# A change to a kernel

A Trainium2 kernel in raw Bass. Each change is traced through the code before it is run; then its result is given, and at the end why.

## The inputs

From the reference program:

~~~python
kernel_name = 'mk_seq_preln_d1_jaxref_r8_be3f04'
_drawn_inputs = setup_inputs
def setup_inputs(seed: int=0):
    np.random.seed(seed)
    _w = jnp.asarray
    def _L0_attn_setup():
        import jax, jax.numpy as jnp
        import numpy as np
        D_INNER, DT_RANK, D_STATE = (256, 64, 16)
        B_SZ, L = (2, 128)
        key = jax.random.key(seed)
        ks = jax.random.split(key, 4)
        x = jax.random.normal(ks[0], (B_SZ, L, D_INNER), dtype=jnp.float32)
        W_xproj = jax.random.normal(ks[1], (DT_RANK + 2 * D_STATE, D_INNER), dtype=jnp.float32) * (1.0 / np.sqrt(D_INNER))
        W_dt = jax.random.normal(ks[2], (D_INNER, DT_RANK), dtype=jnp.float32) * (1.0 / np.sqrt(DT_RANK))
        b_dt = jax.random.normal(ks[3], (D_INNER,), dtype=jnp.float32) * 0.01
        A_log = jnp.log(jnp.broadcast_to(jnp.arange(1, D_STATE + 1, dtype=jnp.float32), (D_INNER, D_STATE)))
        D = jnp.ones((D_INNER,), dtype=jnp.float32)
        return {'x': x, 'W_xproj': W_xproj, 'W_dt': W_dt, 'b_dt': b_dt, 'A_log': A_log, 'D': D}
    _L0_attn_in = _L0_attn_setup()
    def _L0_ffn_setup():
        import jax, jax.numpy as jnp
        import numpy as np
        B, S, D_IN, D_OUT, E = (4, 128, 256, 256, 32)
        MASK_DENSITY = 0.3
        THRESH = 0.5
        key = jax.random.key(seed)
        k_x, k_w, k_m, k_r = jax.random.split(key, 4)
        x = jax.random.normal(k_x, (B, S, D_IN), dtype=jnp.float32)
        bound = np.sqrt(1.0 / D_IN) * np.sqrt(3.0)
        weight = jax.random.uniform(k_w, (D_OUT, D_IN), minval=-bound, maxval=bound, dtype=jnp.float32)
        scale = jnp.ones((D_OUT,), dtype=jnp.float32)
        expert_masks = (jax.random.uniform(k_m, (E, D_OUT, D_IN)) < MASK_DENSITY).astype(jnp.float32)
        router_w = 0.01 * jax.random.normal(k_r, (E, D_IN), dtype=jnp.float32)
        return {'x': x, 'weight': weight, 'scale': scale, 'expert_masks': expert_masks, 'router_w': router_w}
    _L0_ffn_in = _L0_ffn_setup()
    _d = {'L0_attn_x': _L0_attn_in['x'], 'L0_attn_W_xproj': _L0_attn_in['W_xproj'], 'L0_attn_W_dt': _L0_attn_in['W_dt'], 'L0_attn_b_dt': _L0_attn_in['b_dt'], 'L0_attn_A_log': _L0_attn_in['A_log'], 'L0_attn_D': _L0_attn_in['D'], 'L0_ffn_weight': _L0_ffn_in['weight'], 'L0_ffn_scale': _L0_ffn_in['scale'], 'L0_ffn_expert_masks': _L0_ffn_in['expert_masks'], 'L0_ffn_router_w': _L0_ffn_in['router_w']}
    _x0 = _d['L0_attn_x']
    _d['L0_attn_x'] = jax.random.normal(jax.random.fold_in(jax.random.key(seed), 1), (2, 1024, 256), dtype=_x0.dtype)
    del _x0
    return _d
def setup_inputs(seed=0):
    import zlib
    import numpy as np
    out = dict(_drawn_inputs(seed))
    spreads = {'L0_attn_D': (1.0, 0.2), 'L0_ffn_scale': (1.0, 0.2)}
    factors = {'L0_attn_b_dt': 8.0}
    for name, (base, spread) in spreads.items():
        noise = np.random.default_rng([zlib.crc32(name.encode()), seed]).standard_normal(out[name].shape)
        drawn = base * np.exp(spread * noise) if base else spread * noise
        out[name] = jnp.asarray(drawn.astype(out[name].dtype))
    for name, factor in factors.items():
        out[name] = (out[name] * factor).astype(out[name].dtype)
    return out
~~~

## The kernel

This version passes the check below. Parts that the changes do not touch are left out, as marked.

~~~python
import concourse.bass as bass
from concourse import mybir
from contextlib import ExitStack
P = 128
B, L, D = 2, 1024, 256
R, N = 64, 16
E = 32
T = B * L
TB = T // P
LB = L // P
DH = D // P
HC = 512
LH = L // HC
M = 64
TILES = 64
SLOTS = TILES * M
BLOCKS = SLOTS // P
QUADS = TILES // 4
# ... lines 19 to 27 stand in the diff
def selective_scan_then_routed_ternary_ffn(nc, x, w_xproj, w_dt, b_dt, a_log, d_skip,
                                           weight, scale, masks, router_w, consts, out):
    fp32, fp16, bf16 = mybir.dt.float32, mybir.dt.float16, mybir.dt.bfloat16
# ... lines 31 to 36 stand in the diff
            return ctx.enter_context(nc.sbuf_tensor(name, shape, dt))
        def sem(name):
            return ctx.enter_context(nc.semaphore(name))
        cst = sb("cst", [P, C_END])
        ident = cst[:, C_ID:C_ID + P]
# ... lines 42 to 45 left out
        pick = sb("pick", [96, E], bf16)
# ... lines 47 to 49 left out
        rows = sb("rows", [P, TB, ROW])
        delta_and_u = rows[:, :, :].rearrange("p t c -> p (t c)")
        delta = delta_and_u[:, 0:DH * T].rearrange("p (h l) -> p h l", h=DH)
        u = delta_and_u[:, DH * T:2 * DH * T].rearrange("p (h l) -> p h l", h=DH)
        yT = xn[:, :, :].rearrange("p t d -> p (t d)").rearrange("p (b h l) -> p b h l", b=B, h=DH)
        bdt = sb("bdt", [P, DH])
        dsk = sb("dsk", [P, DH])
        xd = sb("xd", [96, L])
        alog = sb("alog", [P, DH, N])
        a_exp = sb("a_exp", [P, DH, N])
        a_neg = sb("a_neg", [P, DH, N])
# ... lines 61 to 63 left out
        rwT = sb("rwT", [P, DH, E])
        rw_part = sb("rw_part", [P, DH, E])
        rw_mid = sb("rw_mid", [P, DH, E])
        w_nat = sb("w_nat", [P, DH, D])
        wqT = sb("wqT", [P, DH, D], fp16)
        rw_nat = wqT[:, :, :].rearrange("p h o -> p (h o)").bitcast(fp32)[0:E, :]
        diag_d = sb("diag_d", [P, DH, P])
        bc3 = sb("bc3", [96, T], bf16)
# ... lines 72 to 76 left out
        rr = sb("rr", [P, TB])
        rt = sb("rt", [P, TB])
# ... lines 79 to 90 stand in the diff
        flat = "p a l -> p (a l)"
        before = prod[:, :, :].rearrange(flat)
        wx_nat = before[0:96, 1024:1024 + D]
        wd_nat = before[:, 1536:1536 + DH * R].rearrange("p (h r) -> p h r", h=DH)
# ... lines 95 to 101 left out
        after = dA[:, :, :].rearrange(flat)
# ... lines 103 to 105 left out
        past = after[0:TILES, 4 * TB * E:4 * TB * E + E]
# ... lines 107 to 116 stand in the diff
        first = sb("first", [P, TB])
        oh = spare[:, 0:TB * E // 2].bitcast(bf16).rearrange("p (t e) -> p t e", t=TB)
        cnt, cnt_t, ntile, incl, base = (spare[:, TB * E // 2 + n * E:TB * E // 2 + (n + 1) * E] for n in range(5))
# ... lines 120 to 122 left out
        te_f = route[0:TILES, 0, L // 2:L // 2 + 1]
# ... lines 124 to 136 stand in the diff
        s_early = sem("early_weights_loaded")
        s_alog = sem("a_log_loaded")
        s_late = sem("late_weights_loaded")
        s_mask = [sem(f"mask_loaded{j}") for j in range(4)]
        s_zero = sem("zeros_ready")
        s_zeroed = sem("sorted_zeroed")
        s_cast = sem("constants_cast")
        s_wq = sem("ternary_ready")
        s_wps = sem("weights_transposed")
        s_wsb = sem("weights_evacuated")
        s_w2 = sem("second_layer_weights_evacuated")
# ... lines 148 to 155 left out
        s_xnps = sem("xn_transposed")
        s_xnsb = sem("xnT_ready")
        s_xd = sem("projected")
        s_low = sem("xd_ready")
        s_bchi = sem("bc_high_ready")
        s_rest = sem("bc_rest_ready")
        s_bcmid = sem("bc_middle_ready")
        s_bclow = sem("bc_low_ready")
        s_bc3 = sem("bc3_ready")
        s_z = sem("z_ready")
        s_abs = sem("abs_ready")
        s_exp = sem("softplus_exp_ready")
        s_soft = sem("log1p_ready")
        s_delta = sem("delta_ready")
        s_u = sem("u_ready")
        s_diag = sem("diag_ready")
        s_pick = sem("pick_ready")
        s_idbf = sem("bf16_identity_ready")
# ... lines 174 to 181 stand in the diff
        s_prod = sem("product_ready")
        s_sum = sem("product_summed")
        s_mps = sem("mask_transposed")
        s_wt = sem("mask_evacuated")
        s_wm = sem("expert_weights_ready")
        s_yT = sem("yT_ready")
# ... lines 188 to 195 left out
        s_logit = sem("logits_ready")
# ... lines 197 to 212 left out
        s_none = sem("no_token_found")
        s_to = sem("to_token_ready")
        s_ysb = sem("tiles_scaled")
        s_fin = sem("block_finished")
# ... lines 217 to 222 left out
        lanes = slice(R, 96)
        PROMPT = 2
# ... lines 225 to 232 stand in the diff
        HIGH_AT = {8: 0, 10: 1}
# ... lines 234 to 237 left out
        def _(sp):
            for q in range(4):
                sp.dma_start(x_sb[:, 4 * q:4 * q + 4, :], x_v[:, q // 2, 4 * (q % 2):4 * (q % 2) + 4, :]).then_inc(s_x[q], 16)
            sp.dma_start(w_nat[:, :, :], weight.rearrange("(h p) i -> p h i", p=P)).then_inc(s_late, 16)
            sp.dma_start(rw_nat[:, :], router_w).then_inc(s_late, 16)
# ... lines 243 to 261 stand in the diff
                if g >= 4:
                    sp.wait_ge(s_tps, 2 * g - 6)
                    sp.wait_ge(s_fin, 4 * g - 12)
                if g == 0:
                    sp.dma_start(xs_sb[:, 0, 0:2, :], xs_v[0, :, 0:2, :]).then_inc(s_xs0, 16)
                    sp.dma_start(xs_sb[:, 0, 2:4, :], xs_v[0, :, 2:4, :]).then_inc(s_xs[0], 16)
                else:
                    sp.dma_start(xs_sb[:, g % 4, :, :], xs_v[g]).then_inc(s_xs[g % 4], 16)
        @block.gpsimd
        def _(pool):
            pool.memset(zero[:, :], 0.0).then_inc(s_zero, 1)
            pool.wait_ge(s_late, 16 * LATE)
            pool.wait_ge(s_cst, 16)
            pool.tensor_scalar(w_neg[:, :, :], w_nat[:, :, :], -0.25, None, ALU.is_lt).then_inc(s_sign, 1)
            pool.tensor_scalar(w_pos[:, :, :], w_nat[:, :, :], 0.25, None, ALU.is_gt).then_inc(s_sign, 1)
            pool.wait_ge(s_sign, 2)
            pool.tensor_tensor(w_nat[:, :, :], w_pos[:, :, :], w_neg[:, :, :], ALU.subtract).then_inc(s_wq, 1)
            for dh in range(DH):
                pool.tensor_scalar(diag_d[:, dh, :], ident, dsk[:, dh:dh + 1], None, ALU.mult).then_inc(s_diag, 1)
            pool.wait_ge(s_rstd, 2)
# ... lines 282 to 293 stand in the diff
                                   ALU.subtract).then_inc(s_rest, 1)
                pool.wait_ge(s_rest, c + 1)
            def bc_subtract_middle(c):
# ... lines 297 to 320 stand in the diff
                if t % LB == 0:
                    pool.wait_ge(s_topw, t // LB + 1)
                if t >= LB and t % 4 == 0:
# ... lines 324 to 335 left out
        def _(act):
# ... lines 337 to 348 left out
            def xnT_out(b, q, src):
                act.wait_ge(s_xnps, DH * LH * b + q + 1)
                dh, c = q % DH, q // DH
                act.activation(xnT[:, dh, b * L + c * HC:b * L + (c + 1) * HC], src, ACT.Copy).then_inc(s_xnsb, 1)
            def low_out(b, c, src):
                act.wait_ge(s_xd, LH * b + c + 1)
# ... lines 355 to 360 stand in the diff
                bias = bdt[:, dh:dh + 1]
                act.wait_ge(s_z, m + 1)
                if m >= 4:
                    act.wait_ge(s_delta, m - 3)
                act.activation(zb[:, m % 4, :], src, ACT.Identity, bias=bias)
                act.activation(soft[:, m % 4, :], src, ACT.Abs, bias=bias).then_inc(s_abs, 1)
                act.wait_ge(s_abs, m + 1)
                act.activation(soft[:, m % 4, :], soft[:, m % 4, :], ACT.Exp, scale=-1.0).then_inc(s_exp, 1)
                act.wait_ge(s_exp, m + 1)
                act.activation(soft[:, m % 4, :], soft[:, m % 4, :], ACT.Ln, bias=1.0).then_inc(s_soft, 1)
            def bc_move(c, part):
                src = (bc_mid, bc_low)[part]
                act.activation(bc3[32 * part:32 * part + 32, L + c * HC:L + (c + 1) * HC], src[lanes, c, :],
                               ACT.Copy).then_inc(s_bc3, 1)
# ... lines 375 to 384 left out
            rstd_guess(2, slice(LB, TB))
            low_out(0, 1, bank[:, 5, :])
            for m in range(2):
# ... lines 388 to 477 stand in the diff
                               ACT.Copy).then_inc(s_x1, 1)
            def apply(t):
                act.activation(xn[:, t, :], x1[:, t, :], ACT.Identity, scale=rstd[:, t:t + 1],
                               bias=shift[:, t:t + 1]).then_inc(s_xn2, 1)
            def high_part(q):
                act.activation(high_low[:, 4 * q:4 * q + 4, 0:D], xn[:, 4 * q:4 * q + 4, :], ACT.Copy).then_inc(s_hi, 1)
            def exp_of(half):
# ... lines 485 to 491 stand in the diff
                y_out(GROUPS - 1, c)
            rstd_guess(3, slice(0, LB))
# ... lines 494 to 529 left out
        def _(dve):
# ... lines 531 to 583 left out
            def delta_u(m):
                b, dh, c = m // 4, m // 2 % DH, m % 2
                cols = slice(b * L + c * HC, b * L + (c + 1) * HC)
                dve.wait_ge(s_soft, m + 1)
                dve.scalar_tensor_tensor(delta[:, dh, cols], zb[:, m % 4, :], 0.0, soft[:, m % 4, :], ALU.max, ALU.add).then_inc(s_delta, 1)
                dve.wait_ge(s_delta, m + 1)
                dve.tensor_tensor(u[:, dh, cols], delta[:, dh, cols], xnT[:, dh, cols], ALU.mult).then_inc(s_u, 1)
# ... lines 591 to 598 left out
            norm_apply(2, slice(LB, TB), s_xn, apply=POOLED)
            dve.wait_ge(s_amul, 1)
            dve.tensor_scalar(a_neg[:, :, :], a_exp[:, :, :], -1.0, None, ALU.mult).then_inc(s_a, 1)
# ... lines 602 to 638 stand in the diff
                    if t % 2 == 0:
                        dve.wait_ge(s_x1, t // 2 + 1)
                    last = dve.bn_stats(st[:, t, :], x1[:, t, :])
# ... lines 642 to 644 left out
                for t in range(half * LB, half * LB + LB):
                    last = dve.bn_aggr(mv[:, t, :], st[:, t, :])
# ... lines 647 to 672 left out
            def scaled(half):
                t = slice(half * LB, (half + 1) * LB)
                dve.tensor_tensor(diff[:, t, :], diff[:, t, :], rstd[:, t].unsqueeze(2).to_broadcast([P, LB, E]),
                                  ALU.mult).then_inc(s_diffs, 1)
            def weights(half):
# ... lines 678 to 681 left out
                dve.tensor_copy(token[:, t], cst[:, C_TOK + half * LB:C_TOK + (half + 1) * LB]).then_inc(s_topw, 1)
            stats(0, 0)
            stats(0, 1)
# ... lines 685 to 693 stand in the diff
            then_next(dve.tensor_scalar(cnt[:, :], upto[:, TB - 1::TB], float(M - 1), None, ALU.add))
            dve.tensor_tensor(where[:, :, :], bank[:, rank_bank, :].rearrange("p (t e) -> p t e", e=E),
                              upto[:, :].rearrange("p (e t) -> p t e", e=E), ALU.add).then_inc(s_inblk, 1)
# ... lines 697 to 719 left out
            for q in range(Q4 // 2, Q4):
                dve.wait_ge(s_hi, q + 1)
                dve.tensor_tensor(high_low[:, 4 * q:4 * q + 4, D:2 * D], xn[:, 4 * q:4 * q + 4, :],
# ... lines 723 to 731 stand in the diff
                here = slice(2 * f, 2 * f + 2)
# ... lines 733 to 750 stand in the diff
                for s in range(8):
                    finish(i * 8 + s, s, i * 16 + 16, sent=i * 64 + 32 * (s // 4))
        @block.tensor
        def _(pe):
# ... lines 755 to 790 left out
            def prepare(k):
                if k in SOFT_AT:
                    m = SOFT_AT[k]
                    pe.wait_ge(s_abs, m)
                    pe.wait_ge(s_low, LH if m < 4 else B * LH)
                    delta_in(m, w_ps)
                if k in PROJECT_AT:
                    c = PROJECT_AT[k]
                    pe.wait_ge(s_abs, 4)
                    pe.wait_ge(s_low, LH + c)
                    project(1, c, w_ps)
# ... lines 802 to 821 stand in the diff
                for ic in range(DH):
                    for oc in range(DH):
                        mm = pe.transpose(mask_ps[:, ic * D + oc * P:ic * D + (oc + 1) * P],
                                          mask_upper[:, j, oc, ic * P:(ic + 1) * P], ident_bf[:, :])
                mm.then_inc(s_mps, 1)
            def skip_and_residual(g, t):
                b, dh = g // DH, g % DH
                cols = yacc[:, t * P:(t + 1) * P]
                pe.matmul(cols, diag_d[:, dh, :], xnT[:, dh, b * L + t * P:b * L + (t + 1) * P],
                          start=False, stop=False, skip_group_check=True)
                pe.matmul(cols, x_sb[:, b * LB + t, dh * P:(dh + 1) * P], ident,
                          start=False, stop=False, skip_group_check=True)
            def sums(k, j, first=False, last=False, apart=False):
                pe.wait_ge(s_prod, k + 1)
                for c in range(LH):
                    mm = pe.matmul(yacc[:, c * HC:(c + 1) * HC], ident, prod[:, j, c * HC:(c + 1) * HC],
                                   start=first, stop=last, skip_group_check=True)
                    if apart and c == 0:
                        mm.then_inc(s_sum, 1)
                mm.then_inc(s_sum, 1)
            for q in range(DH):
                turn_xn(1, q, bank[:, xn_bank[q], :])
            pe.wait_ge(s_abs, 2)
            for q in range(DH, DH * LH):
# ... lines 846 to 914 stand in the diff
                        blk = 2 * r + t
# ... lines 916 to 945 stand in the diff
            pe.wait_ge(s_oh, 2)
# ... lines 947 to 1024 left out
~~~

## The check

Each version is built for the chip and then run in the instruction-level simulator with its race detector on. The run must end, and the outputs must be finite and agree with the reference within bounds. A version can fail by a data race, a semaphore race, a deadlock, NaN or inf, wrong values, a read of memory that it has not written, or a refusal by the build. The simulator fills memory that was never written with NaN and refuses most reads of bytes that still belong to an earlier tile.

## Change 1, to the kernel above

~~~diff
--- before.py
+++ after.py
@@ -19,9 +19,11 @@
 LOADS = QUADS // 2
 ROW = 2 * D + 2
 RING = 4
+POOL_STATES = (2, 5, 8, 11, 14)
 GROUPS = B * DH
 TURNS = GROUPS * N
 MASK_FROM = N + 4
+SPAN = 2 * D + 2 - D
 SKIP = 2 * T
 EPS = 1e-5
 C_ID, C_TRI, C_ONE, C_RE, C_TILE, C_GO, C_TOK, C_END = 0, 128, 256, 384, 416, 480, 992, 1008
@@ -31,6 +33,7 @@
     i32 = mybir.dt.int32
     ALU, ACT, AX = mybir.AluOpType, mybir.ActivationFunctionType, mybir.AxisListType
     xs = nc.dram_tensor("sorted_tokens", (SLOTS, ROW), fp32, kind="Internal").ap()
+    bc_rows = nc.dram_tensor("bc_rows", (B, 2 * N, L), fp32, kind="Internal").ap()
     ctx = ExitStack()
     with ctx:
         def sb(name, shape, dt=fp32):
@@ -79,12 +82,12 @@
         rstd = sb("rstd", [P, TB])
         shift = sb("shift", [P, TB])
         dA = sb("dA", [P, RING, L])
-        route = sb("route", [P, 2, L])
         xs_sb = sb("xs_sb", [P, 4, 4, ROW])
         h_and_prod = xs_sb[:, :, :, :].rearrange("p s t c -> p (s t c)")
         h = h_and_prod[:, 0:RING * L].rearrange("p (a l) -> p a l", a=RING)
         prod = h_and_prod[:, RING * L:2 * RING * L].rearrange("p (a l) -> p a l", a=RING)
-        cb = sb("cb", [P, 2, L])
+        cb = sb("cb", [P, RING, L])
+        route = cb[:, 2:4, :]
         mask_sb = sb("mask_sb", [P, 4, DH, D])
         mask_upper = mask_sb[:, :, :, :].bitcast(bf16).rearrange("p j h (i w) -> p j h i w", w=2)[:, :, :, :, 1]
         wT = sb("wT", [P, E, DH, D], fp16)
@@ -107,10 +110,10 @@
         xsT = xn[:, :, :].rearrange("p t d -> p (t d)")[:, 0:2 * 2 * 4 * 3 * M // 2].bitcast(fp16).rearrange(
             "p (j b q t) -> p j b q t", j=2, b=2, q=4)
         xsT_tiles = xsT.rearrange("p j b q (s t) -> p j (b q) s t", t=M)
-        y_sb = cb[:, :, :].rearrange("p j (q t d) -> p (j q) t d", t=2, d=D)
+        y_sb = cb[:, 0:2, :].rearrange("p j (q t d) -> p (j q) t d", t=2, d=D)
         high_low = rows[:, :, 0:D].bitcast(fp16)
-        x1 = rows[:, :, D:2 * D]
-        top_w, token = rows[:, :, 2 * D], rows[:, :, 2 * D + 1]
+        x1 = rows[:, :, SPAN:SPAN + D]
+        top_w, token = rows[:, :, SPAN - 2], rows[:, :, SPAN - 1]
         mx = sb("mx", [P, TB])
         se = sb("se", [P, TB])
         spare = route[:, 1, L // 2:L]
@@ -124,13 +127,13 @@
         te = sb("te", [1, TILES], i32)
         no_token = sb("no_token", [P, 8])
         to_token = sb("to_token", [P, 8], i32)
-        zero = sb("zero", [P, ROW // 2])
+        zero = sb("zero", [P, SPAN])
         bank = ctx.enter_context(nc.psum_tensor("bank", [P, 8, HC], fp32))
         yacc = bank[:, 0:2, :].rearrange("p c n -> p (c n)")
         b_ps = [bank[:, 4 - 2 * n:6 - 2 * n, :].rearrange("p c n -> p (c n)") for n in range(2)]
-        c_ps = bank[:, 6, :]
         w_ps = bank[:, 7, :]
-        rw_ps, rw_mid_ps = w_ps[:, 0:DH * E], w_ps[:, DH * E:2 * DH * E]
+        r_ps = bank[:, 6, :]
+        rw_ps, rw_mid_ps = r_ps[:, 0:DH * E], r_ps[:, DH * E:2 * DH * E]
         mask_ps = w_ps[:, 0:DH * D // 2].bitcast(bf16)
         s_x = [sem(f"x_loaded{q}") for q in range(4)]
         s_cst = sem("constants_loaded")
@@ -174,8 +177,10 @@
         s_sign = sem("weight_signs_ready")
         s_dve = sem("dve_step")
         s_bready = sem("b_ready")
-        s_cready = sem("c_ready")
-        s_cevac = sem("c_evacuated")
+        s_dump = sem("bc_rows_written")
+        s_c = [sem(f"c_loaded{j}") for j in range(RING)]
+        s_bload = [sem(f"b_loaded{j}") for j in range(2)]
+        s_gbx = sem("bx_ready_from_gpsimd")
         s_da = sem("decay_ready")
         s_bx = sem("bx_ready")
         s_scan = sem("scan_done")
@@ -225,8 +230,21 @@
         POOLED = TB - 4
         Q4 = TB // 4
         x1_bank = (4, 5, 2, 3, 5, 2, 3, 0)
-        logit_bank = (6, 4)
-        upto_bank, rank_bank, te_bank = 6, 4, 1
+        logit_bank = (6, 7)
+        upto_bank, rank_bank, te_bank = 6, 4, 7
+        sign_ps = bank[:, 1, :]
+        pool_turns = [k for k in range(TURNS) if k % N in POOL_STATES]
+        of_pool = [sum(1 for p in pool_turns if p < k) for k in range(TURNS + 1)]
+        of_dve = [k - of_pool[k] for k in range(TURNS + 1)]
+        masks_done = MASK_FROM + E
+        def b_buffer(k):
+            half = of_pool[k] % 2
+            if k < masks_done:
+                return yT[:, 1, half, :]
+            return mask_sb[:, 2 * half:2 * half + 2, :, :].rearrange("p j h i -> p (j h i)")
+        ROUTER_AT, CENTRE_AT, SIGNS_AT = MASK_FROM, MASK_FROM + 2, MASK_FROM + 4
+        LOGITS_AT = {2 * N + 8 + t: t for t in range(LB)}
+        HALF_LOGITS_AT = {3 * N + 8 + t: t for t in range(LB)}
         SOFT_AT = {1: 2, 4: 3, 11: 4, 13: 5, 15: 6, 17: 7}
         DELTA_AT = {2: 2, 5: 3, 12: 4, 14: 5, 16: 6, 18: 7}
         PROJECT_AT = {7: 0, 9: 1}
@@ -243,19 +261,58 @@
             sp.dma_start(dsk[:, :], d_skip.rearrange("(h p) -> p h", p=P),
                          allow_slow_non_contiguous=True).then_inc(s_late, 16)
             sp.dma_start(scale_bc[:, :], scale.partition_broadcast(P)).then_inc(s_late, 16)
+            def write_bc(b):
+                sp.wait_ge(s_low, LH * (b + 1))
+                sp.dma_start(bc_rows[b, :, :], xd[lanes, :]).then_inc(s_dump, 16)
+            def load_c(k):
+                b, n = k // (DH * N), k % N
+                if k >= RING:
+                    sp.wait_ge(s_prod, k - RING + 1)
+                if k % (DH * N) == 0:
+                    sp.wait_ge(s_dump, 16 * (b + 1))
+                sp.dma_start(cb[:, k % RING, :], bc_rows[b, N + n, :].partition_broadcast(P)).then_inc(s_c[k % RING], 16)
+            def load_b(i):
+                k = pool_turns[i]
+                b, n = k // (DH * N), k % N
+                if i >= 2:
+                    sp.wait_ge(s_scan, pool_turns[i - 2] + 1)
+                if k >= masks_done:
+                    sp.wait_ge(s_mps, E - 2 + 2 * (i % 2))
+                sp.dma_start(b_buffer(k), bc_rows[b, n, :].partition_broadcast(P)).then_inc(s_bload[i % 2], 16)
+            def load_mask(e):
+                if e >= 4:
+                    sp.wait_ge(s_mps, e - 3)
+                sp.dma_start(mask_sb[:, e % 4, :, :], masks[e:e + 1, :, :].rearrange("e (h p) i -> p (e h) i", p=P)
+                             ).then_inc(s_mask[e % 4], 16)
+            def write_zeros(blk):
+                sp.dma_start(xs[blk * P:(blk + 1) * P, 0:SPAN], zero[:, :]).then_inc(s_zeroed, 16)
+            write_bc(0)
+            load_c(0)
+            load_c(1)
+            if pool_turns:
+                sp.wait_ge(s_xnps, 2 * DH * LH)
+                load_b(0)
+            load_c(2)
+            load_c(3)
+            if pool_turns:
+                load_b(1)
             sp.wait_ge(s_zero, 1)
-            sp.wait_ge(s_scan, 1)
-            sp.dma_start(xs.rearrange("(p t) (a c) -> p (t a) c", p=P, a=2),
-                         zero[:, :].unsqueeze(1).to_broadcast([P, BLOCKS * 2, ROW // 2])).then_inc(s_zeroed, 16)
-            def load_mask(e, j):
-                sp.dma_start(mask_sb[:, j, :, :], masks[bass.ds(e, 1), :, :].rearrange("e (h p) i -> p (e h) i", p=P)
-                             ).then_inc(s_mask[j], 16)
-            for j in range(4):
-                load_mask(j, j)
-            with sp.Fori(1, E // 4) as i:
-                for j in range(4):
-                    sp.wait_ge(s_mps, i * 4 + (j - 3))
-                    load_mask(i * 4 + j, j)
+            for k in range(TURNS):
+                if k + RING < TURNS:
+                    load_c(k + RING)
+                if k < N:
+                    write_zeros(2 * k)
+                    write_zeros(2 * k + 1)
+                if k == N - 4:
+                    write_bc(1)
+                if k in pool_turns and of_pool[k] + 2 < len(pool_turns):
+                    load_b(of_pool[k] + 2)
+                e = k - MASK_FROM + 8
+                if 0 <= e < 4:
+                    load_mask(e)
+                e = k - MASK_FROM + 3
+                if 4 <= e < E:
+                    load_mask(e)
             xs_v = xs.rearrange("(g t p) c -> g p t c", t=4, p=P)
             sp.wait_ge(s_scat, 16 * TB)
             for g in range(LOADS):
@@ -282,12 +339,18 @@
             for t in range(POOLED, TB):
                 pool.tensor_scalar(xn[:, t, :], x_sb[:, t, :], mv[:, t, 0:1], rstd[:, t:t + 1],
                                    ALU.subtract, ALU.mult).then_inc(s_xnpool, 1)
-            def product(k, j, head=False):
-                pool.wait_ge(s_cevac, k * 2 + 2)
+            def bx(k):
+                i, b, dh = of_pool[k], k // (DH * N), k // N % DH
+                pool.wait_ge(s_bload[i % 2], 16 * (i // 2 + 1))
+                pool.wait_ge(s_u, 2 if k < N else 4 if k < 2 * N else 8)
+                pool.tensor_tensor(b_buffer(k), b_buffer(k), u[:, dh, b * L:(b + 1) * L], ALU.mult).then_inc(s_gbx, 1)
+            def product(k):
+                j = k % RING
+                pool.wait_ge(s_c[j], 16 * (k // RING + 1))
                 pool.wait_ge(s_scan, k + 1)
-                if not head:
+                if k >= RING:
                     pool.wait_ge(s_sum, k - 3)
-                pool.tensor_tensor(prod[:, j, :], h[:, j, :], cb[:, j % 2, :], ALU.mult).then_inc(s_prod, 1)
+                pool.tensor_tensor(prod[:, j, :], h[:, j, :], cb[:, j, :], ALU.mult).then_inc(s_prod, 1)
             def bc_subtract_high(c):
                 pool.wait_ge(s_bchi, c + 1)
                 pool.tensor_tensor(bc_rest[lanes, c, :], xd[lanes, c * HC:(c + 1) * HC], bc3[lanes, L + c * HC:L + (c + 1) * HC],
@@ -297,24 +360,23 @@
                 pool.wait_ge(s_bcmid, c + 1)
                 pool.tensor_tensor(bc_low[lanes, c, :], bc_rest[lanes, c, :], bc_mid[lanes, c, :], ALU.subtract).then_inc(s_bclow, 1)
                 pool.wait_ge(s_bclow, c + 1)
-            for k in range(N):
-                product(k, k % RING, head=(k < RING))
+            for k in range(TURNS):
+                if k + 2 in pool_turns:
+                    bx(k + 2)
+                product(k)
                 if k in HIGH_AT or k in MIDDLE_AT:
                     pool.wait_ge(s_prod, k + 1)
                 if k in HIGH_AT:
                     bc_subtract_high(HIGH_AT[k])
                 if k in MIDDLE_AT:
                     bc_subtract_middle(MIDDLE_AT[k])
-            with pool.Fori(N // RING, TURNS // RING) as i:
-                for j in range(RING):
-                    product(i * RING + j, j)
             for q in range(Q4 // 2):
                 pool.wait_ge(s_hi, q + 1)
                 pool.tensor_tensor(high_low[:, 4 * q:4 * q + 4, D:2 * D], xn[:, 4 * q:4 * q + 4, :],
                                    high_low[:, 4 * q:4 * q + 4, 0:D], ALU.subtract).then_inc(s_lo, 1)
             pool.wait_ge(s_lo, Q4 // 2)
             pool.memset(xsT_tiles[:, :, :, 1, :].rearrange("p j a t -> p (j a) t"), 0.0).then_inc(s_pad, 1)
-            pool.wait_ge(s_zeroed, 16)
+            pool.wait_ge(s_zeroed, 16 * BLOCKS)
             for t in range(TB):
                 if t == 0 or t == PROMPT:
                     pool.wait_ge(s_pos, 1 if t == 0 else 2)
@@ -355,6 +417,7 @@
                 if b:
                     act.wait_ge(s_z, DH * LH)
                     act.wait_ge(s_bc3, LH)
+                    act.wait_ge(s_dump, 16)
                 act.activation(xd[:, c * HC:(c + 1) * HC], src[0:96, :], ACT.Copy).then_inc(s_low, 1)
             def soft_part(m, src):
                 dh = m // 2 % DH
@@ -388,90 +451,62 @@
                 soft_part(m, bank[:, m, :])
             for q in range(DH * LH):
                 xnT_out(1, q, bank[:, xn_bank[q], :])
-            def c_row(k, j, c, head=False):
-                if not head and c == 0:
-                    act.wait_ge(s_prod, k - 1)
-                act.wait_ge(s_cready, k * 2 + (c + 1))
-                act.activation(cb[:, j % 2, c * HC:(c + 1) * HC], c_ps, ACT.Copy).then_inc(s_cevac, 1)
             def mask_out(e):
                 act.wait_ge(s_mps, e + 1)
-                act.activation(wT[:, bass.ds(e, 1), :, :].rearrange("p e h o -> p (e h o)"), mask_ps, ACT.Copy).then_inc(s_wt, 1)
-            def decay(g, n, j, k, head=False):
-                if not head:
-                    act.wait_ge(s_scan, k - 3)
-                b, dh = g // DH, g % DH
-                act.activation(dA[:, j, :], delta[:, dh, b * L:(b + 1) * L], ACT.Exp,
-                               scale=a_neg[:, dh, bass.ds(n, 1)]).then_inc(s_da, 1)
+                act.activation(wT[:, e, :, :].rearrange("p h o -> p (h o)"), mask_ps, ACT.Copy).then_inc(s_wt, 1)
+            def decay(k):
+                b, dh, n = k // (DH * N), k // N % DH, k % N
+                if k in pool_turns:
+                    to = b_ps[k % 2]
+                    if k >= 2:
+                        act.wait_ge(s_scan, k - 1)
+                else:
+                    to = dA[:, k % RING, :]
+                    if k >= RING:
+                        act.wait_ge(s_scan, k - 3)
+                act.activation(to, delta[:, dh, b * L:(b + 1) * L], ACT.Exp, scale=a_neg[:, dh, n:n + 1]).then_inc(s_da, 1)
             def y_out(g, c=None):
                 act.wait_ge(s_sum, N * (g + 1) if c is None else TURNS + c)
                 cols = slice(0, L) if c is None else slice(c * HC, (c + 1) * HC)
                 act.activation(yT[:, g // DH, g % DH, cols], yacc[:, cols], ACT.Copy).then_inc(s_yT, 1)
-            def turn(g, n, j, k, head=False, mask=None, before=None):
-                c_row(k, j, 0, head=head)
-                if mask is not None:
-                    mask_out(mask)
-                if before is not None:
-                    before()
-                c_row(k, j, 1, head=head)
             act.wait_ge(s_a, 1)
             act.wait_ge(s_delta, 2)
-            decay(0, 0, 0, 0, head=True)
-            for k in range(N):
+            decay(0)
+            for k in range(TURNS):
                 if k + 1 == N:
                     act.wait_ge(s_delta, 4)
-                    decay(1, 0, 0, k + 1)
-                else:
-                    decay(0, k + 1, (k + 1) % RING, k + 1, head=(k + 1 < RING))
-                turn(0, k, k % RING, k, head=(k < 2))
+                if k + 1 == 2 * N:
+                    act.wait_ge(s_delta, B * DH * LH)
+                if k + 1 < TURNS:
+                    decay(k + 1)
+                if 0 <= k - MASK_FROM < E:
+                    mask_out(k - MASK_FROM)
+                if k >= N and k % N == 2:
+                    y_out(k // N - 1)
                 if k in SOFT_AT:
                     soft_part(SOFT_AT[k], w_ps)
                 if k in PROJECT_AT:
                     low_out(1, PROJECT_AT[k], w_ps)
-            for g in range(1, GROUPS):
-                base = g * N
-                for n in range(RING):
-                    k = base + n
-                    decay(g, n + 1, (n + 1) % RING, k + 1)
-                    turn(g, n, n, k, mask=k - MASK_FROM if 0 <= k - MASK_FROM < E else None,
-                         before=(lambda: y_out(g - 1)) if n == 2 else None)
-                    if k in SOFT_AT:
-                        soft_part(SOFT_AT[k], w_ps)
-                    if g == 1 and n >= 2:
-                        if n == 2:
-                            act.wait_ge(s_bcmid, LH)
-                            act.wait_ge(s_bclow, LH)
-                        for part in range(2):
-                            bc_move(n - 2, part)
-                if g == 1:
-                    act.wait_ge(s_delta, B * DH * LH)
-                masked = base + RING - MASK_FROM < E
-                with act.Fori(1, N // RING - 1) as i:
-                    for j in range(RING):
-                        if j + 1 < RING:
-                            decay(g, i * RING + (j + 1), j + 1, i * RING + (base + j + 1))
-                        else:
-                            decay(g, i * RING + RING, 0, i * RING + (base + RING))
-                        turn(g, None, j, i * RING + (base + j), mask=i * RING + (base + j - MASK_FROM) if masked else None)
-                for n in range(N - RING, N):
-                    k = base + n
-                    if n + 1 < N:
-                        decay(g, n + 1, (n + 1) % RING, k + 1)
-                    elif g + 1 < GROUPS:
-                        decay(g + 1, 0, 0, k + 1)
-                    turn(g, n, n % RING, k, mask=k - MASK_FROM if masked else None)
-                    if g + 1 == GROUPS and n == N - RING:
-                        act.wait_ge(s_wps, 2)
-                        act.activation(rwT[:, :, :], rw_ps.rearrange("p (h e) -> p h e", h=DH), ACT.Copy).then_inc(s_w2, 1)
-                        act.activation(rw_part[:, :, :], rw_ps.rearrange("p (h e) -> p h e", h=DH), ACT.Copy,
-                                       scale=-1.0 / D).then_inc(s_w2, 1)
-                    if g + 1 == GROUPS and n == N - 2:
-                        act.wait_ge(s_wps, 3)
-                        act.activation(rw_mid[:, :, :], rw_mid_ps.rearrange("p (h e) -> p h e", h=DH), ACT.Copy).then_inc(s_w2, 1)
+                if k in (N + 2, N + 3):
+                    if k == N + 2:
+                        act.wait_ge(s_bcmid, LH)
+                        act.wait_ge(s_bclow, LH)
+                    for part in range(2):
+                        bc_move(k - N - 2, part)
+                if k == ROUTER_AT + 1:
+                    act.wait_ge(s_wps, 2)
+                    act.activation(rwT[:, :, :], rw_ps.rearrange("p (h e) -> p h e", h=DH), ACT.Copy).then_inc(s_w2, 1)
+                    act.activation(rw_part[:, :, :], rw_ps.rearrange("p (h e) -> p h e", h=DH), ACT.Copy,
+                                   scale=-1.0 / D).then_inc(s_w2, 1)
+                if k == CENTRE_AT + 1:
+                    act.wait_ge(s_wps, 3)
+                    act.activation(rw_mid[:, :, :], rw_mid_ps.rearrange("p (h e) -> p h e", h=DH), ACT.Copy).then_inc(s_w2, 1)
+                if k == SIGNS_AT + 1:
+                    act.wait_ge(s_wps, 4)
+                    act.activation(wqT[:, :, :], r_ps.rearrange("p (h o) -> p h o", h=DH), ACT.Copy).then_inc(s_w2, 1)
             act.activation(ident16[:, :], ident, ACT.Copy).then_inc(s_cast, 1)
             act.activation(tri_bf[:, :], cst[:, C_TRI:C_TRI + P], ACT.Copy).then_inc(s_cast, 1)
             act.activation(ones_bf[:, :], cst[:, C_ONE:C_ONE + P], ACT.Copy).then_inc(s_cast, 1)
-            act.wait_ge(s_wps, 4)
-            act.activation(wqT[:, :, :], w_ps.rearrange("p (h o) -> p h o", h=DH), ACT.Copy).then_inc(s_w2, 1)
             def x1_out(r):
                 act.wait_ge(s_yps, r + 1)
                 act.activation(x1[:, 2 * r:2 * r + 2, :], bank[:, x1_bank[r], :].rearrange("p (t d) -> p t d", d=D),
@@ -485,7 +520,9 @@
                 t = slice(half * LB, (half + 1) * LB)
                 act.wait_ge(s_diffs, half + 1)
                 act.activation(ex[:, t, :], diff[:, t, :], ACT.Exp).then_inc(s_ex, 1)
-            act.wait_ge(s_bx, TURNS)
+            act.wait_ge(s_bx, of_dve[TURNS])
+            if pool_turns:
+                act.wait_ge(s_gbx, len(pool_turns))
             for r in range(4):
                 x1_out(r)
             for c in range(LH):
@@ -602,37 +639,31 @@
             bc_parts()
             for m in range(2):
                 delta_u(m)
-            def scan(g, k, j, head=False):
-                b, dh = g // DH, g % DH
-                dve.wait_ge(s_bready, k + 1)
-                dve.tensor_tensor(b_ps[j % 2], b_ps[j % 2], u[:, dh, b * L:(b + 1) * L], ALU.mult).then_inc(s_bx, 1)
-                dve.wait_ge(s_bx, k + 1)
+            def scan(k):
+                b, dh, j = k // (DH * N), k // N % DH, k % RING
+                if k in pool_turns:
+                    decays, bx = b_ps[k % 2], b_buffer(k)
+                    dve.wait_ge(s_gbx, of_pool[k] + 1)
+                else:
+                    decays, bx = dA[:, j, :], b_ps[k % 2]
+                    dve.wait_ge(s_bready, of_dve[k] + 1)
+                    dve.tensor_tensor(bx, bx, u[:, dh, b * L:(b + 1) * L], ALU.mult).then_inc(s_bx, 1)
+                    dve.wait_ge(s_bx, of_dve[k] + 1)
                 dve.wait_ge(s_da, k + 1)
-                if not head:
+                if k >= RING:
                     dve.wait_ge(s_prod, k - 3)
-                dve.tensor_tensor_scan(h[:, j, :], dA[:, j, :], b_ps[j % 2], 0.0, ALU.mult, ALU.add).then_inc(s_scan, 1)
+                dve.tensor_tensor_scan(h[:, j, :], decays, bx, 0.0, ALU.mult, ALU.add).then_inc(s_scan, 1)
             dve.wait_ge(s_u, 2)
-            for k in range(N):
-                scan(0, k, k % RING, head=(k < RING))
+            for k in range(TURNS):
+                if k % N == 0 and k:
+                    dve.wait_ge(s_u, 4 if k == N else 8)
+                scan(k)
                 if k in DELTA_AT:
                     delta_u(DELTA_AT[k])
                 if k in HIGH_AT:
                     bc_high(HIGH_AT[k])
                 if k in MIDDLE_AT:
                     bc_middle(MIDDLE_AT[k])
-            dve.wait_ge(s_u, 4)
-            for n in range(RING):
-                scan(1, N + n, n)
-                if N + n in DELTA_AT:
-                    delta_u(DELTA_AT[N + n])
-            with dve.Fori(1, N // RING) as i:
-                for j in range(RING):
-                    scan(1, i * RING + (N + j), j)
-            dve.wait_ge(s_u, 8)
-            for g in range(2, GROUPS):
-                with dve.Fori(0, N // RING) as i:
-                    for j in range(RING):
-                        scan(g, i * RING + (g * N + j), j)
             x_wait = False
             def stats(half, first):
                 for t in range(half * LB + first * 4, half * LB + first * 4 + 4):
@@ -685,9 +716,9 @@
             largest(0)
             rstd_and_shift(0)
             one_hot(0)
-            scaled(0)
             largest(1)
             one_hot(1)
+            scaled(0)
             weights(0)
             dve.wait_ge(s_rank, 1)
             then_next(dve.tensor_tensor_scan(upto[:, :], cst[:, C_GO:C_GO + E * TB], bank[:, upto_bank, :], 0.0, ALU.mult, ALU.add))
@@ -723,9 +754,10 @@
                                   high_low[:, 4 * q:4 * q + 4, 0:D], ALU.subtract).then_inc(s_lov, 1)
             dve.wait_ge(s_wt, E)
             dve.wait_ge(s_w2, 4)
+            dve.wait_ge(s_wps, 5)
             for e in range(0, E, 8):
                 eight = wT[:, e:e + 8, :, :].rearrange("p e h o -> p e (h o)")
-                signs = w_ps if e < E // 2 else wqT[:, :, :].rearrange("p h o -> p (h o)")
+                signs = sign_ps if e < E // 2 else wqT[:, :, :].rearrange("p h o -> p (h o)")
                 dve.tensor_tensor(eight, eight, signs.unsqueeze(1).to_broadcast([P, 8, DH * D]), ALU.mult).then_inc(s_wm, 1)
             def finish(q, s, times, sent=None):
                 f, rows_of = s % 4, xs_sb[:, s // 2, 2 * (s % 2):2 * (s % 2) + 2, :]
@@ -733,18 +765,18 @@
                 dve.wait_ge(s_xs0 if s == 0 and sent is None else s_xs[s // 2], times)
                 if sent is not None:
                     dve.wait_ge(s_out[f], sent)
-                dve.tensor_scalar(no_token[:, here], rows_of[:, :, 2 * D + 1], 0.0, float(SKIP), ALU.is_equal, ALU.mult).then_inc(s_none, 1)
+                dve.tensor_scalar(no_token[:, here], rows_of[:, :, SPAN - 1], 0.0, float(SKIP), ALU.is_equal, ALU.mult).then_inc(s_none, 1)
                 dve.wait_ge(s_mm, q + 1)
                 dve.tensor_tensor(y_sb[:, f, :, :], bank[:, 2 + f, :].rearrange("p (t d) -> p t d", t=2),
                                   scale_bc[:, :].unsqueeze(1).to_broadcast([P, 2, D]), ALU.mult).then_inc(s_ysb, 1)
                 dve.wait_ge(s_none, q + 1)
-                dve.scalar_tensor_tensor(to_token[:, here], no_token[:, here], -1.0, rows_of[:, :, 2 * D + 1],
+                dve.scalar_tensor_tensor(to_token[:, here], no_token[:, here], -1.0, rows_of[:, :, SPAN - 1],
                                          ALU.add, ALU.add).then_inc(s_to, 1)
                 dve.wait_ge(s_ysb, q + 1)
                 dve.wait_ge(s_to, q + 1)
                 for blk in range(2):
-                    dve.scalar_tensor_tensor(y_sb[:, f, blk, :], y_sb[:, f, blk, :], rows_of[:, blk, 2 * D:2 * D + 1],
-                                             rows_of[:, blk, D:2 * D], ALU.mult, ALU.add).then_inc(s_fin, 1)
+                    dve.scalar_tensor_tensor(y_sb[:, f, blk, :], y_sb[:, f, blk, :], rows_of[:, blk, SPAN - 2:SPAN - 1],
+                                             rows_of[:, blk, SPAN:SPAN + D], ALU.mult, ALU.add).then_inc(s_fin, 1)
             for s in range(8):
                 finish(s, s, 16, sent=32 if s >= 4 else None)
             with dve.Fori(1, QUADS // 8) as i:
@@ -802,20 +834,21 @@
             pe.wait_ge(s_pick, 1)
             pe.wait_ge(s_idbf, 1)
             pe.wait_ge(s_diag, DH)
-            def b_rows(b, n, j, k, head=False):
-                if not head:
+            def b_rows(k):
+                b, n = k // (DH * N), k % N
+                if k >= 2:
                     pe.wait_ge(s_scan, k - 1)
                 for c in range(LH):
                     cols = slice(b * L + c * HC, b * L + (c + 1) * HC)
-                    mm = pe.matmul(b_ps[j % 2][:, c * HC:(c + 1) * HC], pick[:, bass.ds(n, 1)].to_broadcast([96, P]),
+                    mm = pe.matmul(b_ps[k % 2][:, c * HC:(c + 1) * HC], pick[:, n:n + 1].to_broadcast([96, P]),
                                    bc3[:, cols], start=True, stop=True)
                 mm.then_inc(s_bready, 1)
-            def c_row(b, n, k, c, head=False):
-                cols = slice(b * L + c * HC, b * L + (c + 1) * HC)
-                if not (head and c == 0):
-                    pe.wait_ge(s_cevac, k * 2 + c)
-                pe.matmul(c_ps, pick[:, bass.ds(n + N, 1)].to_broadcast([96, P]), bc3[:, cols],
-                          start=True, stop=True).then_inc(s_cready, 1)
+            def turn_signs(dst):
+                for ic in range(DH):
+                    for oc in range(DH):
+                        mm = pe.transpose(dst[:, ic * D + oc * P:ic * D + (oc + 1) * P],
+                                          w_nat[:, oc, ic * P:(ic + 1) * P], ident)
+                mm.then_inc(s_wps, 1)
             def turn_mask(e, j, times):
                 pe.wait_ge(s_mask[j], times)
                 pe.wait_ge(s_wt, e)
@@ -846,69 +879,54 @@
                 turn_xn(1, q, bank[:, xn_bank[q], :])
             pe.wait_ge(s_bc3, LH)
             pe.wait_ge(s_low, LH)
-            b_rows(0, 0, 0, 0, head=True)
+            b_rows(0)
             pe.wait_ge(s_xnsb, DH * LH + 3)
-            for k in range(N):
-                if k:
-                    b_rows(0, k, k, k, head=(k == 1))
-                c_row(0, k, k, 0, head=(k == 0))
+            def logits(half, t, dh, first):
+                return pe.matmul(bank[:, logit_bank[half], t * E:(t + 1) * E], yT[:, half, dh, t * P:(t + 1) * P],
+                                 rw_mid[:, dh, :], start=first, stop=(dh == DH - 1), skip_group_check=True)
+            for k in range(TURNS):
+                g, n = k // N, k % N
+                if k == 2 * N:
+                    pe.wait_ge(s_bc3, LH + 4)
+                if k and k not in pool_turns:
+                    b_rows(k)
+                if 0 <= k - MASK_FROM < E:
+                    turn_mask(k - MASK_FROM, k % 4, 16 * ((k - MASK_FROM) // 4 + 1))
+                if k >= N and n == 2:
+                    pe.wait_ge(s_yT, g)
                 if k >= 2:
-                    sums(k - 2, (k - 2) % RING, first=(k == 2))
-                if RING <= k < RING + LB:
-                    skip_and_residual(0, k - RING)
-                c_row(0, k, k, 1)
+                    sums(k - 2, (k - 2) % RING, first=(n == 2), last=(n == 1))
+                if RING <= n < RING + LB:
+                    skip_and_residual(g, n - RING)
                 if k == 1:
                     pe.wait_ge(s_xnsb, 2 * DH * LH)
                 prepare(k)
-            for g in range(1, GROUPS):
-                base, b = g * N, g // DH
-                if g == DH:
-                    pe.wait_ge(s_bc3, LH + 4)
-                for n in range(RING):
-                    k = base + n
-                    b_rows(b, n, n, k)
-                    c_row(b, n, k, 0)
-                    if 0 <= k - MASK_FROM < E:
-                        turn_mask(k - MASK_FROM, n, 16 * ((k - MASK_FROM) // 4 + 1))
-                    if n == 2:
-                        pe.wait_ge(s_yT, g)
-                    sums(k - 2, (n - 2) % RING, first=(n == 2), last=(n == 1))
-                    c_row(b, n, k, 1)
-                    prepare(k)
-                if g == 1:
-                    pe.wait_ge(s_abs, B * DH * LH)
-                masked = base + RING - MASK_FROM < E
-                if not masked:
-                    pe.wait_ge(s_wt, E)
-                    pe.wait_ge(s_wq, 1)
+                if k == ROUTER_AT:
                     for dh in range(DH):
                         mm = pe.transpose(rw_ps[:, E * dh:E * dh + E], rw_nat[:, dh * P:(dh + 1) * P], ident[0:E, 0:E])
                     mm.then_inc(s_wps, 1)
-                for n in range(RING, N):
-                    k = base + n
-                    b_rows(b, n, n % RING, k)
-                    c_row(b, n, k, 0)
-                    if masked:
-                        turn_mask(k - MASK_FROM, n % RING, 16 * ((k - MASK_FROM) // 4 + 1))
-                    sums(k - 2, (n - 2) % RING)
-                    if n < RING + LB:
-                        skip_and_residual(g, n - RING)
-                    c_row(b, n, k, 1)
-                    if g + 1 == GROUPS and n == N - 3:
-                        pe.wait_ge(s_w2, 2)
-                        for dh in range(DH):
-                            here = rw_mid_ps[:, E * dh:E * dh + E]
-                            pe.matmul(here, ident, rwT[:, dh, :], start=True, stop=False)
-                            pe.matmul(here, cst[:, C_ONE:C_ONE + P], rw_part[:, 0, :], start=False, stop=False)
-                            mm = pe.matmul(here, cst[:, C_ONE:C_ONE + P], rw_part[:, 1, :], start=False, stop=True)
-                        mm.then_inc(s_wps, 1)
-                    if g + 1 == GROUPS and n == N - 1:
-                        pe.wait_ge(s_w2, 3)
-                        for ic in range(DH):
-                            for oc in range(DH):
-                                mm = pe.transpose(w_ps[:, ic * D + oc * P:ic * D + (oc + 1) * P],
-                                                  w_nat[:, oc, ic * P:(ic + 1) * P], ident)
-                        mm.then_inc(s_wps, 1)
+                if k == CENTRE_AT:
+                    pe.wait_ge(s_w2, 2)
+                    for dh in range(DH):
+                        here = rw_mid_ps[:, E * dh:E * dh + E]
+                        pe.matmul(here, ident, rwT[:, dh, :], start=True, stop=False)
+                        pe.matmul(here, cst[:, C_ONE:C_ONE + P], rw_part[:, 0, :], start=False, stop=False)
+                        mm = pe.matmul(here, cst[:, C_ONE:C_ONE + P], rw_part[:, 1, :], start=False, stop=True)
+                    mm.then_inc(s_wps, 1)
+                if k == SIGNS_AT:
+                    pe.wait_ge(s_w2, 3)
+                    pe.wait_ge(s_wq, 1)
+                    turn_signs(r_ps)
+                if k in LOGITS_AT:
+                    pe.wait_ge(s_w2, 4)
+                    for dh in range(DH):
+                        mm = logits(0, LOGITS_AT[k], dh, first=(dh == 0))
+                    if LOGITS_AT[k] == LB - 1:
+                        mm.then_inc(s_logit, 1)
+                if k in HALF_LOGITS_AT:
+                    pe.wait_ge(s_wt, E)
+                    pe.wait_ge(s_yT, GROUPS - 1)
+                    logits(1, HALF_LOGITS_AT[k], 0, first=(HALF_LOGITS_AT[k] == 0))
             def turn_x1(r):
                 for t in range(2):
                     for dh in range(DH):
@@ -916,30 +934,23 @@
                         mm = pe.transpose(bank[:, x1_bank[r], t * D + dh * P:t * D + (dh + 1) * P],
                                           yT[:, blk // LB, dh, (blk % LB) * P:(blk % LB + 1) * P], ident)
                 mm.then_inc(s_yps, 1)
-            def logits(half, c):
-                for t in range(4 * c, 4 * c + 4):
-                    for dh in range(DH):
-                        mm = pe.matmul(bank[:, logit_bank[half], t * E:(t + 1) * E], yT[:, half, dh, t * P:(t + 1) * P],
-                                       rw_mid[:, dh, :], start=(dh == 0), stop=(dh == DH - 1))
-                return mm
             sums(TURNS - 2, (TURNS - 2) % RING)
             pe.wait_ge(s_scan, TURNS - 1)
             turn_x1(0)
             turn_x1(1)
-            pe.wait_ge(s_cevac, TURNS * LH)
-            logits(0, 0)
             pe.wait_ge(s_scan, TURNS)
             turn_x1(2)
             turn_x1(3)
             sums(TURNS - 1, (TURNS - 1) % RING, last=True, apart=True)
-            logits(0, 1).then_inc(s_logit, 1)
+            for c in range(LH):
+                pe.wait_ge(s_yT, GROUPS + c)
+                for t in range(4 * c, 4 * c + 4):
+                    mm = logits(1, t, 1, first=False)
+            mm.then_inc(s_logit, 1)
             pe.wait_ge(s_x1, 4)
-            pe.wait_ge(s_yT, GROUPS)
-            logits(1, 0)
-            pe.wait_ge(s_yT, GROUPS + 1)
-            logits(1, 1).then_inc(s_logit, 1)
             for r in range(4, 8):
                 turn_x1(r)
+            turn_signs(sign_ps)
             def keep_clock(n, dst):
                 for _ in range(n):
                     pe.matmul(dst, ident16[:, :], wT[:, 0, :, :].rearrange("p h o -> p (h o)"), start=True, stop=True)
~~~

### Trace

1. Diff, in order.
 - Constants: `POOL_STATES`, `SPAN` = 258.
 - DRAM `bc_rows`.
 - `cb` grows to 4 slots and `route` becomes `cb[:, 2:4]`; `y_sb` takes slots 0 and 1.
 - Row layout: `x1` at 258..513, `top_w` at 256, `token` at 257; `zero` is 258 wide.
 - PSUM: `c_ps` is gone; `r_ps` is bank 6; logits go to banks 6 and 7, `te_bank` is 7, `sign_ps` is bank 1.
 - Semaphores: `s_dump`, `s_c`, `s_bload`, `s_gbx`.
 - SP: C rows, B rows, zeros and masks in one unrolled loop.
 - Pool: `bx` for 20 turns; products read `cb[:, k % 4]`.
 - ACT: decays of pool turns go to `b_ps`; router and sign copies are re-timed.
 - DVE: scan takes either source; `scaled(0)` moves; waits `s_wps` 5.
 - PE: one loop over 64 turns, with logits inside it and a second sign transpose.

2. Space. `cb` gains 2·1024·4 = 8192 B and `route` gives up 8192 B; `zero` gains 4 B. Nothing to add up.

3. Turn lists. With N = 16, `pool_turns` = 2, 5, 8, 11, 14, 18, 21, 24, 27, 30, 34, 37, 40, 43, 46, 50, 53, 56, 59, 62. So index 14 is turn 46, index 15 is 50, index 16 is 53, index 17 is 56. `MASK_FROM` = 20 and `masks_done` = 52.

4. C rows. Load k goes to slot k % 4 and waits `s_prod` ≥ k−3, so product k−4, the slot's last reader, is done. The product waits `16 * (k // RING + 1)`; one semaphore per slot, with at most one load in flight on it. `write_bc(0)` waits `s_low` 2, and batch 1's overwrite of `xd` waits `s_dump` 16. These agree.

5. B buffers before turn 52 lie in `yT[:, 1, half]`, which is `xn` of batch 1. Could load 0 overwrite `xn` before it is transposed? `sp.wait_ge(s_xnps, 2 * DH * LH)` is 8, all eight transposes. At the far end, ACT writes `yT[:, 1, 0]` with `y_out(2)` at k = 50. The last B buffer of half 0 there is turn 46; `decay(51)`, earlier in ACT's stream, waits `s_scan` ≥ 48, so scan 46 has finished. Half 1 ends with turn 50, and `y_out(3, c)` waits for the last sums. No overlap.

6. B buffers from turn 52 lie in `mask_sb`. Index 16 (turn 53) has half 0, slots 0 and 1, last held by masks 28 and 29. `load_b` waits `s_mps` ≥ `E - 2 + 2 * (i % 2)` = 30, that is masks 0 to 29 transposed. The bytes are protected. Can SP reach that value where the wait stands?

7. SP's loop calls `load_b(of_pool[k] + 2)` when k is a pool turn. For k = 46, `of_pool[46]` = 14, so this is `load_b(16)`. Within the iteration the order is `load_c`, zeros, `write_bc`, `load_b`, then masks. The mask line is `e = k - MASK_FROM + 3`: at k = 46, e = 46 − 20 + 3 = 29. `load_mask(29)` therefore stands after `load_b(16)` in the same iteration. By k = 45 the last issued mask is 28.

8. Who raises `s_mps` to 30? Only `turn_mask`, once per mask (`mm.then_inc(s_mps, 1)`), which `load_mask`'s own `s_mps >= e - 3` agrees with. The thirtieth increment is `turn_mask(29)`, at PE turn 49: `turn_mask(k - MASK_FROM, k % 4, 16 * ((k - MASK_FROM) // 4 + 1))` gives slot 1 and 16·8 = 128. It begins with `pe.wait_ge(s_mask[j], times)`. `s_mask[1]` receives masks 1, 5, 9, 13, 17, 21, 25, 29: eight loads, 128 in all. Without mask 29 it stands at 112.

9. Is there another path for mask 29? The first mask line admits only 0 ≤ e < 4, at k = 12..15. The second gives each e from 4 to 31 exactly once, e at k = e + 17, so 29 only at k = 46. All of SP's DMA commands for masks come from that one stream, and the Trainium skill states that any semaphore wait of a DMA happens on the issuing sequencer before dispatch. SP cannot pass its wait to reach the later mask load.

10. Cycle: SP at k = 46 waits for `s_mps` 30; PE at turn 49 waits for `s_mask[1]` 128; that needs `load_mask(29)`, which stands behind SP's wait. C loads are issued through 50, so nothing holds PE up before turn 49, but it cannot go beyond. ACT's `mask_out(29)` then waits for `s_mps` 30 as well, and the others run dry behind it. No timing changes this.

11. Earlier turns, to see whether something fails before. At k = 43, `load_b(15)` is turn 50 < 52, no mask wait. Sums follow by two turns; `b_rows(k)` waits `s_scan` k−1 and the pool turn's decay into `b_ps[k % 2]` waits the same, so scan k−2, the bank pair's last reader, is over. `bx` waits `s_u` 2, 4, 8 by group. Router transposes at k = 20, router matmuls at k = 22 and sign transposes at k = 24 use bank 6, apart from masks in bank 7, and ACT's copies in bank 6 are waited by `s_w2`. Logits at 40..47 start after `s_w2` 4 and `s_yT` 2, waited at k = 34. No fault found there.

12. Later places. `HALF_LOGITS_AT` starts bank 7 once and waits `s_wt` E. `turn_signs(sign_ps)` overwrites bank 1 after `s_yT` 5, when `y_out` has read it. The zeros now cover only `xs[..., 0:SPAN]`, while `xs_v[g]` loads whole rows: in slots without a token columns 258..513 are never written, and `finish` adds them. That would be a read of unwritten DRAM, NaN in rows later skipped. It lies far beyond turn 49.

13. Weighing. The SP–PE cycle is certain on every schedule and met at turn 46 to 49 of the scan phase; the unwritten `x1` columns come only in the sorted-token phase, which cannot be reached. The forecast is a deadlock.

Verdict before the run: it deadlocks (chance of passing: 3 in 100).

### Result

The version deadlocked.

~~~text
DeadlockException: Deadlock detected!
simulate(): machine quiescent with 18 timeline(s) still parked — deadlock:
  core 0 I-1171: parked on SemWait { wait: SyncWait { sync_type: semaphore, id: 161, ant_name: Some("mask_transposed"), wait_mode: sem_ge_imm, wait_value: Some(30), wait_reg: None }, receive_overhead_ns: 8 }
  core 0 I-1711: parked on SemWait { wait: SyncWait { sync_type: semaphore, id: 147, ant_name: Some("b_ready"), wait_mode: sem_ge_imm, wait_value: Some(36), wait_reg: None }, receive_overhead_ns: 7 }
[cut]
~~~

## Trying a fix

Steps 7 to 10 found it: I-1171 is `load_b(16)` waiting for `mask_transposed` 30 ahead of `load_mask(29)`. I-1711, `b_ready` 36, is DVE at turn 51 behind the stalled PE; the rest is cut. The mask must be issued first.

~~~diff
--- before.py
+++ after.py
@@ -306,6 +306,4 @@
                 if k == N - 4:
                     write_bc(1)
-                if k in pool_turns and of_pool[k] + 2 < len(pool_turns):
-                    load_b(of_pool[k] + 2)
                 e = k - MASK_FROM + 8
                 if 0 <= e < 4:
@@ -314,4 +312,6 @@
                 if 4 <= e < E:
                     load_mask(e)
+                if k in pool_turns and of_pool[k] + 2 < len(pool_turns):
+                    load_b(of_pool[k] + 2)
             xs_v = xs.rearrange("(g t p) c -> g p t c", t=4, p=P)
             sp.wait_ge(s_scat, 16 * TB)
~~~

At k = 46 mask 29 now precedes the wait for 30, and C rows are issued through 50, enough for PE turn 49. At k = 50, `load_b(17)` waits for 32 with mask 31 issued at k = 48. No count changes. The main risk is the never-zeroed `x1` columns of empty slots, which may be harmless if those rows are skipped; left-out scratch placement is a lesser one. Chance of passing: 77 in 100.

The patched version produced NaN or inf.

~~~text
NonfiniteError: sorted_tokens has 19200 nan elements, 14.591439688715955%
~~~

### A second try, on top of the first

The first fault is gone, since the reads of `sorted_tokens` come after the scans; a hidden one now shows. The 19200 NaN elements are 14.59% of 131584 = 128·2·514, the size of the first load, `xs_v[0, :, 0:2, :]`. They equal 75·256: likely 75 slots without a token, each lacking its 256 columns of `x1`. `write_zeros` clears only `0:SPAN`, 258 columns, while ROW is 514 and `x1` stands at 258 to 513. The new `write_zeros` set this off; the removed transfer cleared whole rows. The repair must clear all 514 columns of every block. Repeating 257 zeros twice within each transfer does so with the present `zero` tile and leaves the awaited count at 16·BLOCKS; a wider tile would need more SBUF.

~~~diff
--- before.py
+++ after.py
@@ -286,5 +286,6 @@
                              ).then_inc(s_mask[e % 4], 16)
             def write_zeros(blk):
-                sp.dma_start(xs[blk * P:(blk + 1) * P, 0:SPAN], zero[:, :]).then_inc(s_zeroed, 16)
+                sp.dma_start(xs[blk * P:(blk + 1) * P, :].rearrange("p (a c) -> p a c", a=2),
+                             zero[:, 0:ROW // 2].unsqueeze(1).to_broadcast([P, 2, ROW // 2])).then_inc(s_zeroed, 16)
             write_bc(0)
             load_c(0)
~~~

Two repeats of 257 columns fill all 514, and 32 blocks of 128 rows fill all 4096 slots, so every load reads written values. The gpsimd engine still waits for 16·BLOCKS before it scatters, so tokens land after the zeros. No tile grows. The broadcast form follows the removed transfer, over a slice. What remains is a possible fault in `finish` or the later PSUM banks, which the run had not reached. Chance of passing: 87 in 100.

The patched version passed the check.

The run confirms both mends together: it ends and its outputs agree (not run on a chip). The patch cures both faults. It gives up the narrower zeroing: whole rows are written again. That I-1171 is `load_b(16)` is unproven: ACT's `mask_out(29)` waits for 30 too. The first try's "may be harmless" was refuted, for this check, by the second run. The 75 slots remain an inference.

## Why change 1 failed

The rule comes from the code: one stream issues in program order, so the producer of a wait must not stand behind that wait. Before the change, SP issued masks with no B load between them. A chip would hang too: the Trainium skill puts a DMA's semaphore wait on the issuing sequencer before dispatch, and names unsatisfiable waits as a cause of hangs.

The second rule, for this check: a whole-row load needs every column of that row written, even where the row is later skipped. The old transfer supplied this.

The trace in hindsight. The forecast of a deadlock was right, and steps 6 to 10 decided it. Step 12's second fault was real: the second run met it, as NaN in `sorted_tokens`, and the patched version writes whole rows. Step 5's early reuse of `yT` depends on left-out readers of `xn`; the passing run shows no fault there.

To carry over. When loops are unrolled into one DMA-issuing stream, take each wait inserted there, find the increment that meets it, and check that nothing this increment depends on stands later in that same stream. When a zeroing write is narrowed, check that later loads read only columns that something still writes.
